# A change to a kernel

A Trainium2 kernel in Tile for eight cores. Each change is traced through the code before it is run; then its result is given, and at the end why.

## The inputs

From the reference program:

~~~python
kernel_name = 'mk_seq_postln_d1_jaxref_r4_d93ed7'
~~~

The reference program's inputs, by name, type and shape, before any split over the cores:

~~~text
L0_attn_x: bfloat16 [2, 2048, 256]
L0_attn_w_dw: bfloat16 [256, 3]
L0_attn_w_pw: bfloat16 [256, 256]
L0_attn_w_qkv: bfloat16 [768, 256]
L0_attn_w_o: bfloat16 [256, 256]
L0_attn_w_gate: bfloat16 [256, 256]
L0_attn_b_gate: bfloat16 [256]
L0_attn_ln_g: bfloat16 [256]
L0_attn_ln_b: bfloat16 [256]
L0_attn_w_moe_gate: bfloat16 [4, 256]
L0_attn_w1: bfloat16 [4, 1024, 256]
L0_attn_b1: bfloat16 [4, 1024]
L0_attn_w2: bfloat16 [4, 256, 1024]
L0_attn_b2: bfloat16 [4, 256]
L0_ffn_W_router: bfloat16 [256, 8]
L0_ffn_b_router: bfloat16 [8]
L0_ffn_W1: bfloat16 [8, 256, 1024]
L0_ffn_b1: bfloat16 [8, 1024]
L0_ffn_W2: bfloat16 [8, 1024, 256]
L0_ffn_b2: bfloat16 [8, 256]
~~~

## The kernel

This version passes the check below. Parts that the changes do not touch are left out, as marked.

~~~python
import numpy as np
import ml_dtypes
import concourse.bass as bass
from concourse import mybir
from concourse.libnrt import PhysicalAddress, logical_to_physical_core_id
from concourse.kernels.custom_comms.operand import get_peer_info
BF = mybir.dt.bfloat16
F32 = mybir.dt.float32
I32 = mybir.dt.int32
U32 = mybir.dt.uint32
ACT = mybir.ActivationFunctionType
ALU = mybir.AluOpType
AX = mybir.AxisListType
ENGT = mybir.EngineType
NOSYNC = mybir.DependencyInfo(mybir.DependencyClass.NoSync, mybir.DependencyReason.DATA)
ALL8 = [list(range(8))]
NPBF = ml_dtypes.bfloat16
T = 512
NB = 4
D = 256
HB = 2
HT = 256
def input_shard_spec():
    return {
        "L0_attn_w1": (("core_a", "core_b"), "hbm", None),
        "L0_attn_w2": (("core_a", "core_b"), None, "hbm"),
    }
def _tables():
# ... lines 29 to 35 left out
    cs = np.zeros((4, 128, 2, T), np.float32)
# ... lines 37 to 44 left out
    ident = np.eye(128)
    z = np.zeros((128, 128))
    rot = np.zeros((128, 128))
# ... lines 48 to 51 left out
    con1 = np.concatenate(
        [np.tile(causal, (1, 4)), np.tile((causal - 1) * 1e30, (1, 4)), bd, bd], axis=1
# ... lines 54 to 65 left out
    even = ((d // 16) % 2 == 0).astype(np.float32)
    conf = np.concatenate([ident, np.arange(8)[None, :].repeat(128, 0)], axis=1).astype(np.float32)
    pc = np.zeros((8, 128, 12), np.float32)
# ... lines 69 to 76 left out
def _peer(arm, q):
    ph = logical_to_physical_core_id(arm.logical - arm.logical % 8 + q, arm.node_id_4)
    return PhysicalAddress.from_phys(ph, node_id=arm.node_id_4)
def _engines(src, dst):
    return bin(get_peer_info(src, dst).peer_dma_mask).count("1")
def kernel(tc, ins, outs):
    from contextlib import ExitStack
    with ExitStack() as es:
        _body(tc, ins, outs, es)
def _body(tc, ins, outs, es):
    from contextlib import ExitStack
    nc = tc.nc
    V, S, G, PE = nc.vector, nc.scalar, nc.gpsimd, nc.tensor
# ... lines 90 to 98 left out
    ps = es.enter_context(tc.psum_pool(name="ps", bufs=1))
    def ct(shape, dt, name, tag=None):
        return cp.tile(shape, dt, name=name, tag=tag or name)
    def wt(shape, dt, name, tag=None, bufs=2):
        return wk.tile(shape, dt, name=name, tag=tag or name, bufs=bufs)
    def pmm(shape, dt=F32):
        return ps.tile(shape, dt, name="mm", tag="mm", bufs=3)
    turns = {"tr": 0, "acc": 0}
    def pone(name, i, shape, dt=F32):
        return ps.tile(shape, dt, name=name + str(i), tag=name + str(i), bufs=1)
    def ptr(shape, dt=BF):
        turns["tr"] ^= 1
        return pone("tr", turns["tr"], shape, dt)
    def pacc(shape, dt=F32):
        turns["acc"] ^= 1
        return pone("acc", turns["acc"], shape, dt)
    def pfa(shape, dt=F32):
        return ps.tile(shape, dt, name="fa", tag="fa", bufs=1)
    def behind(m, first):
        tc.add_manual_dep(m.ins, first.ins.name, NOSYNC, reason="first write of the bank")
# ... lines 119 to 121 left out
    nc.scalar.dma_start(out=idt[:], in_=id_d[:, :])
    x_tok = ct([128, NB, D], BF, "x_tok")
    nc.sync.dma_start(out=x_tok[:], in_=x[bass.ds(pid * T, T), :].rearrange("(b p) d -> p b d", p=128))
    wpn = ct([128, 2, D], BF, "wpn")
# ... lines 126 to 131 left out
    nc.scalar.dma_start(out=wqn[:], in_=ins["L0_attn_w_qkv"].rearrange("(b p) d -> p b d", p=128))
    pc = ct([128, 12], F32, "pc")
    nc.sync.dma_start(out=pc[:], in_=pc_d[bass.ds(pid * 128, 128), :])
    w1s = ct([128, 4, D], BF, "w1s")
    nc.sync.dma_start(out=w1s[:], in_=ins["L0_attn_w1"].rearrange("a (b p) d -> p (a b) d", p=128))
    cs = ct([128, 2, T], BF, "cs")
    nc.sync.dma_start(out=cs[:].rearrange("p a t -> p (a t)"), in_=cs_d[bass.ds((pid % 4) * 128, 128), :])
    w2s = ct([128, 2, 512], BF, "w2s")
    nc.sync.dma_start(out=w2s[:], in_=ins["L0_attn_w2"].rearrange("a (k p) f -> p (a k) f", p=128))
    con1 = ct([128, 1296], BF, "con1")
    nc.sync.dma_start(out=con1[:], in_=con1_d[:, :])
    won = ct([128, 2, D], BF, "won")
    nc.sync.dma_start(out=won[:], in_=ins["L0_attn_w_o"].rearrange("(b p) d -> p b d", p=128))
    wgn = ct([128, 2, D], BF, "wgn")
    nc.sync.dma_start(out=wgn[:], in_=ins["L0_attn_w_gate"].rearrange("(b p) d -> p b d", p=128))
    bg = ct([128, D], BF, "bg")
    G.memset(bg[:], 0.0)
# ... lines 149 to 169 left out
    nc.sync.dma_start(out=br_b[:], in_=ins["L0_ffn_b_router"].rearrange("(a d) -> a d", a=1).to_broadcast([128, 8]))
    ident = idt[:, 0:128]
    rot = idt[:, 128:256]
    cmask = con1[:, 0:512]
    negm = con1[:, 512:1024]
# ... lines 175 to 182 left out
    iota8 = conf[:, 128:136]
    hm0, hm1 = pc[:, 0:1], pc[:, 1:2]
    even, odd = pc[:, 2:3], pc[:, 3:4]
    rmask = pc[:, 4:12]
    zbf = ct([128, 512], BF, "zbf")
    V.memset(zbf[:], 0.0)
    nhalf = ct([128, 2], F32, "nhalf")
    V.memset(nhalf[:], -0.5)
    va = ct([128, NB, 16, 17], BF, "va")
    G.memset(va[:].rearrange("p b h m -> p (b h m)"), 1.0)
    manual = ExitStack()
    manual.enter_context(tc.manual_schedule(engines={ENGT.PE, ENGT.Activation, ENGT.DVE}))
    wdf = ct([128, 2, 3], F32, "wdf")
    wpd = ct([128, 3, 2, D], BF, "wpd")
    wqT = ct([128, 2, 768], BF, "wqT", "wqT")
    wrT = ct([128, 2, 512], BF, "wrT")
    xT = ct([128, 2, 515], BF, "xT", "xT")
    x1T = ct([128, 2, 513], BF, "x1T")
    wsh = ct([128, 2, 1024], BF, "wsh")
    W8a = ct([128, 8, 1024], BF, "W8a")
    W8b = ct([128, 8, 1024], BF, "W8b")
    qT = ct([128, 2, T], BF, "qT", "qT")
    kT = ct([128, 2, T], BF, "kT")
    kTm = ct([128, 2, 2, T], BF, "kTm", "kTm")
    kt = ct([128, NB, D], BF, "kt", "kt")
    snd = ct([128, 34], F32, "snd")
    rcv = ct([128, 8, 34], F32, "rcv")
    woT = ct([128, 2, D], BF, "woT")
    wgT = ct([128, 2, D], BF, "wgT")
    vc = ct([128, 128], F32, "vc")
    wmg = ct([128, 2, 4], BF, "wmg")
    wr = ct([128, 2, 8], F32, "wr")
    br = ct([128, 8], F32, "br")
    wheel = [0]
    def bank(shape, dt=F32):
        wheel[0] += 1
        return (pmm, pmm, pmm, ptr, ptr)[wheel[0] % 5](shape, dt)
    def keep(n):
        w = pfa([128, 512])
        for _ in range(n):
            PE.matmul(w[:], zbf[:, 0:128], zbf[:], start=True, stop=True)
    keep(10)
    V.tensor_copy(wdf[:], wdw[:])
    pw = [ptr([128, 2, 128]) for _ in range(2)]
    for k in range(2):
        for b in range(2):
            PE.transpose(pw[k][:, b, :], wpn[:, b, k * 128 : k * 128 + 128], ident)
    px = [pmm([128, NB, 128], BF) for _ in range(2)]
    for k in range(2):
        for b in range(NB):
            PE.transpose(px[k][:, b, :], x_tok[:, b, k * 128 : k * 128 + 128], ident)
    ph = pmm([128, 2, 4], BF)
    for k in range(2):
        PE.transpose(ph[:, k, 0:3], x_h[0:3, k * 128 : k * 128 + 128], ident[0:3, 0:3])
    for j in range(3):
        V.tensor_scalar(wpd[:, j, 0, :], pw[0][:].rearrange("p b t -> p (b t)"), wdf[:, 0, j : j + 1], None, ALU.mult)
        S.activation(wpd[:, j, 1, :], pw[1][:].rearrange("p b t -> p (b t)"), ACT.Copy, scale=wdf[:, 1, j : j + 1])
    V.tensor_copy(xT[:, 0, 3:515], px[0][:].rearrange("p b t -> p (b t)"))
    S.copy(xT[:, 1, 3:515], px[1][:].rearrange("p b t -> p (b t)"))
    V.tensor_scalar(xT[:, :, 0:3], ph[:, :, 0:3], hm0, None, ALU.mult)
    def qkw(which, mat, bank_):
        lo = which * 2
        tp = bank_([128, 2, 2, 128], F32)
        for k in range(2):
            for b in range(2):
                PE.matmul(tp[:, k, b, :], wqn[:, lo + b, k * 128 : k * 128 + 128], mat, start=True, stop=True)
        return tp
    def qkw_e(which, dst, tp, eng):
        lo = which * 2
        eng(dst[:, :, lo * 128 : lo * 128 + 256], tp[:].rearrange("p k b t -> p k (b t)"))
    keep(3)
    k0, k1 = qkw(1, ident, pacc), qkw(1, rot, pacc)
    qkw_e(1, wqT, k0, V.tensor_copy)
    qkw_e(1, wrT, k1, S.copy)
    keep(2)
    def share(i):
        tp = [ptr([128, 512]) for _ in range(2)]
        for h in range(2):
            for u in range(4):
                if i == 0:
                    src = w1s[:, u, h * 128 : h * 128 + 128]
                else:
                    fb, k = divmod(h * 4 + u, 2)
                    src = w2s[:, k, fb * 128 : fb * 128 + 128]
                PE.transpose(tp[h][:, u * 128 : u * 128 + 128], src, ident)
        return tp
    def share_e(i, tp):
        V.tensor_copy(wsh[:, i, 0:512], tp[0][:])
        S.copy(wsh[:, i, 512:1024], tp[1][:])
    def share_send(i):
        dst = (W8a, W8b)[i]
        with tc.collective(replica_groups=ALL8, shared_outs=[dst[:]], sems=1) as cc:
            inc = cc.remote_dma_broadcast_einops(dst[:], wsh[:, i, :], remote_sem=cc.sems[0], repeat="R p f -> S p R f")
            cc.wait_inc(cc.sems[0], inc, acquire=[dst[:]])
    def conv(c0, n, m):
        p_ = pmm([128, 257])
        for k in range(2):
            for j in range(3):
                PE.matmul(p_[:, 0:n], wpd[:, j, k, m * 128 : m * 128 + 128], xT[:, k, c0 + j : c0 + j + n], start=(k == 0 and j == 0), stop=False)
        PE.matmul(p_[:, 0:n], ident, xT[:, m, c0 + 2 : c0 + 2 + n], start=False, stop=True)
        (S.copy if m == 0 else V.tensor_copy)(x1T[:, m, c0 : c0 + n], p_[:, 0:n])
    conv(0, 257, 0)
    sh0 = share(0)
    share_e(0, sh0)
    share_send(0)
    conv(0, 257, 1)
    conv(257, 256, 0)
    conv(257, 256, 1)
    def proj(which, c, mat, bank_):
        off = which * 256 + c * 128
        p_ = bank_([128, T], F32)
        for k in range(2):
            PE.matmul(p_[:], mat[:, k, off : off + 128], x1T[:, k, 1:513], start=(k == 0), stop=(k == 1))
        return p_
    def rope(pp, dst, between):
        t0, t1, z, p1c, zp, ez = {}, {}, {}, {}, {}, {}
        for c in range(2):
            t0[c] = wt([128, T], BF, "rp0", None, 4)
            V.tensor_tensor(t0[c][:], pp[c, 0][:], cs[:, 0, :], ALU.mult)
            p1c[c] = wt([128, T], BF, "rp1", None, 3)
            S.copy(p1c[c][:], pp[c, 1][:])
        for c in range(2):
            t1[c] = wt([128, T], BF, "rpt")
            V.tensor_tensor(t1[c][:], p1c[c][:], cs[:, 1, :], ALU.mult)
            z[c] = wt([128, T], BF, "rpz")
            V.tensor_tensor(z[c][:], t0[c][:], t1[c][:], ALU.add)
        between()
        for c in range(2):
            zm = wt([128, T], BF, "rpm")
            V.tensor_scalar(zm[:], z[c][:], 0.0, None, ALU.min)
            zp[c] = wt([128, T], BF, "rpp")
            S.activation(zp[c][:], z[c][:], ACT.Relu)
            ez[c] = wt([128, T], BF, "rpe")
            S.activation(ez[c][:], zm[:], ACT.Exp)
        for c in range(2):
            V.tensor_tensor(dst[:, c, :], zp[c][:], ez[c][:], ALU.add)
    pk = {}
    pk[0, 0], pk[0, 1] = proj(1, 0, wqT, pmm), proj(1, 0, wrT, pmm)
    pk[1, 0], pk[1, 1] = proj(1, 1, wqT, pmm), proj(1, 1, wrT, pacc)
    v0 = qkw(2, ident, pacc)
    qkw_e(2, wqT, v0, S.copy)
    pv = []
    for h in range(2):
        p_ = ptr([128, 2, D], F32)
        for i in range(2):
            b = h * 2 + i
            for k in range(2):
                PE.matmul(p_[:, i, :], x1T[:, k, 1 + b * 128 : 129 + b * 128], wqT[:, k, 512:768], start=(k == 0), stop=(k == 1))
        pv.append(p_)
    rope(pk, kT, lambda: None)
    for h in range(2):
        S.copy(va[:, h * 2 : h * 2 + 2, :, 0:16], pv[h][:].rearrange("p b (h m) -> p b h m", m=16))
    q0, q1 = qkw(0, ident, pacc), qkw(0, rot, pacc)
    qkw_e(0, wqT, q0, V.tensor_copy)
    qkw_e(0, wrT, q1, S.copy)
    h1c = wt([128, 2], F32, "h1c")
    V.tensor_scalar(h1c[:], x1T[:, :, 0], hm0, None, ALU.mult)
    V.scalar_tensor_tensor(x1T[:, :, 0], x1T[:, :, 1], hm1, h1c[:], ALU.mult, ALU.add)
    for c in range(2):
        G.tensor_scalar(kTm[:, 0, c, :], kT[:, c, :], even, None, ALU.mult)
        G.tensor_scalar(kTm[:, 1, c, :], kT[:, c, :], odd, None, ALU.mult)
    tk = [ptr([128, 2, 2, 128]) for _ in range(2)]
    for h in range(2):
        for i in range(2):
            for c in range(2):
                PE.transpose(tk[h][:, i, c, :], kT[:, c, (h * 2 + i) * 128 : (h * 2 + i) * 128 + 128], ident)
    V.tensor_copy(kt[:, 0:2].rearrange("p b d -> p (b d)"), tk[0][:].rearrange("p b c t -> p (b c t)"))
    S.copy(kt[:, 2:4].rearrange("p b d -> p (b d)"), tk[1][:].rearrange("p b c t -> p (b c t)"))
    pq = {}
    pq[0, 0], pq[0, 1] = proj(0, 0, wqT, pmm), proj(0, 0, wrT, pmm)
    def state(n):
        p_ = pacc([128, 2, 136])
        for c in range(2):
            for b in range(n):
                PE.matmul(p_[:, c, :], kt[:, b, c * 128 : c * 128 + 128], va[:, b, c * 8 : c * 8 + 8, :].rearrange("p h m -> p (h m)"), start=(b == 0), stop=(b == n - 1))
        return p_
    p_ = state(NB)
    stm = wt([128, 272], F32, "stm", bufs=1)
    V.tensor_tensor(stm[:], p_[:].rearrange("p c f -> p (c f)"), bd2, ALU.mult)
    V.tensor_reduce(snd[:].rearrange("p (c m) -> p c m", c=2), stm[:].rearrange("p (c h m) -> p c m h", c=2, m=17), AX.X, ALU.add)
    with tc.collective(replica_groups=ALL8, shared_outs=[rcv[:]], sems=1) as cc:
        inc = cc.remote_dma_broadcast_einops(rcv[:], snd[:], remote_sem=cc.sems[0], repeat="R p f -> S p R f")
        cc.wait_inc(cc.sems[0], inc, acquire=[rcv[:]])
    pq[1, 0], pq[1, 1] = proj(0, 1, wqT, pmm), proj(0, 1, wrT, pacc)
    sl = ct([128, 3, 272], BF, "sl", "wqn")
    def prefix(j):
        p_ = state(j + 1)
        V.tensor_tensor(sl[:, j, :], p_[:].rearrange("p c f -> p (c f)"), bd2, ALU.mult)
    rope(pq, qT, lambda: None)
    sh1 = share(1)
    share_e(1, sh1)
    share_send(1)
    prefix(0)
    for src, dst, sc in ((wgn, wgT, 1.0), (won, woT, 0.5)):
        tp = ptr([128, 2, 2, 128])
        for k in range(2):
            for b in range(2):
                PE.transpose(tp[:, k, b, :], src[:, b, k * 128 : k * 128 + 128], ident)
        S.activation(dst[:].rearrange("p k e -> p (k e)"), tp[:].rearrange("p k b t -> p (k b t)"), ACT.Copy, scale=sc)
    dT = ct([128, 2, T], BF, "dT", "w1s")
    G.tensor_tensor(dT[:], x1T[:, :, 1:513], x1T[:, :, 0:512], ALU.subtract)
    gate = ct([128, NB, D], BF, "gate", "w2s")
    def gates_(h):
        p_ = pfa([128, 2, D])
        for i in range(2):
            b = h * 2 + i
            for k in range(2):
                PE.matmul(p_[:, i, :], dT[:, k, b * 128 : b * 128 + 128], wgT[:, k, :], start=(k == 0), stop=False)
            PE.matmul(p_[:, i, :], ones_r0, bg[:], start=False, stop=True)
        S.activation(gate[:, h * 2 : h * 2 + 2, :].rearrange("p b d -> p (b d)"), p_[:].rearrange("p b d -> p (b d)"), ACT.Tanh, scale=0.5)
    x2 = ct([128, NB, D], F32, "x2")
    tp = ptr([128, 128])
    PE.transpose(tp[:], vr[:], ident)
    S.copy(vc[:], tp[:])
    S.copy(wmg[:], tp[:, 116:124].rearrange("p (e k) -> p k e", k=2))
    G.tensor_copy(wr[:], wr_b[:])
    G.tensor_copy(br[:], br_b[:])
    hT = ct([128, 2, T], BF, "hT", "xT")
    gw = ct([128, NB, 4], F32, "gw")
    acc = ct([128, NB, D], F32, "acc")
    gwp = ct([128, NB, 128], BF, "gwp")
    G.memset(gwp[:].rearrange("p b e -> p (b e)"), 0.0)
    def rstd(mv, n):
        rs = wt([128, n], F32, "brs%d" % n)
        V.tensor_scalar(rs[:], mv, 1e-5, None, ALU.add)
        G.tensor_tensor(rs[:], rs[:], nhalf[:, 0:n], ALU.pow)
        return rs
    def stats(mv, src):
        st = wt([128, 6], F32, "bst")
        V.bn_stats(st[:], src)
        V.bn_aggr(mv, st[:])
    A = {}
    def hold(n):
        for _ in range(n):
            yield
    def blk(b):
        return slice(b * 128, b * 128 + 128)
    def scores(b, groups, bank, soft):
        bs = blk(b)
        if ("sT", b) not in A:
            A["sT", b] = wt([128, 4, 512], BF, "sT", "st4", 4)
        sT = A["sT", b]
        P_ = {i: bank([128, 4, 128], F32) for i in groups}
        for i in groups:
            if i in soft:
                PE.matmul(P_[i][:].rearrange("p a t -> p (a t)"), ident, negm, start=True, stop=False, skip_group_check=True)
        for i in groups:
            for c in range(2):
                for j in range(2):
                    PE.matmul(P_[i][:, c * 2 + j, :], kTm[32 * i : 32 * i + 32, j, c, bs], qT[32 * i : 32 * i + 32, c, bs], start=i not in soft, stop=True, skip_group_check=True)
        for i in groups:
            p_ = P_[i][:].rearrange("p a t -> p (a t)")
            if i in soft:
                S.activation(sT[:, i, :], p_, ACT.Relu)
            else:
                V.tensor_tensor(sT[:, i, :], p_, cmask, ALU.mult)
    sp = ct([128, 272], BF, "sp")
    def before():
        rw = wt([128, 8, 34], F32, "stm", bufs=1)
        V.tensor_tensor(rw[:], rcv[:], rmask.unsqueeze(2).to_broadcast([128, 8, 34]), ALU.mult)
        pre = wt([128, 34], F32, "pre")
        V.tensor_reduce(pre[:], rw[:].rearrange("p r m -> p m r"), AX.X, ALU.add)
        for c in range(2):
            V.tensor_tensor(
                sp[:, c * 136 : c * 136 + 136].rearrange("p (h m) -> p h m", m=17),
                bd2[:, 0:136].rearrange("p (h m) -> p h m", m=17),
                pre[:, c * 17 : c * 17 + 17].unsqueeze(1).to_broadcast([128, 8, 17]),
                ALU.mult,
            )
    w1f = ct([128, 16, 1024], BF, "w1f")
# ... lines 453 to 458 left out
    def values(b, bank):
        bs = blk(b)
        sT = A["sT", b]
        av = bank([128, 272], F32)
        first = PE.matmul(av[:], ident, zbf[:, 0:272], start=True, stop=False, skip_group_check=True)
        if b > 0:
            for c in range(2):
                PE.matmul(av[:, c * 136 : c * 136 + 136], qT[:, c, bs], sl[:, b - 1, c * 136 : c * 136 + 136], start=False, stop=False, skip_group_check=True)
        for i in range(4):
            for c in range(2):
                for j in range(2):
                    h = c * 8 + i * 2 + j
                    PE.matmul(av[:, h * 17 : h * 17 + 17], sT[:, i, (c * 2 + j) * 128 : (c * 2 + j) * 128 + 128], va[:, b, h, :], start=False, stop=False, skip_group_check=True)
        for c in range(2):
            PE.matmul(av[:, c * 136 : c * 136 + 136], qT[:, c, bs], sp[:, c * 136 : c * 136 + 136], start=False, stop=(c == 1), skip_group_check=True)
        A["av", b] = av
    def divide(b):
        avv = A["av", b][:].rearrange("p (h m) -> p h m", m=17)
        rd = wt([128, 16], F32, "rd")
        V.tensor_scalar(rd[:], avv[:, :, 16], 1e-6, None, ALU.add)
        V.reciprocal(rd[:], rd[:])
        at = wt([128, 16, 16], BF, "at")
        V.tensor_tensor(at[:], avv[:, :, 0:16], rd[:].unsqueeze(2).to_broadcast([128, 16, 16]), ALU.mult)
        A["at", b] = at
    def turn_at(b):
        at = A["at", b]
        tp = ptr([128, 2, 128])
        for k in range(2):
            PE.transpose(tp[:, k, :], at[:].rearrange("p h m -> p (h m)")[:, k * 128 : k * 128 + 128], ident)
        A["ap", b] = tp
    def turned_at(b, copy):
        aT = wt([128, 2, 128], BF, "aT")
        copy(aT[:], A["ap", b][:])
        A["aT", b] = aT
    def project(b, bank):
        aT = A["aT", b]
        po = bank([128, 2, D], F32)
        for k in range(2):
            PE.matmul(po[:, 1, k * 128 : k * 128 + 128], x1T[:, k, 1 + b * 128 : 129 + b * 128], ident, start=True, stop=True, skip_group_check=True)
        for k in range(2):
            PE.matmul(po[:, 0, :], aT[:, k, :], woT[:, k, :], start=(k == 0), stop=(k == 1), skip_group_check=True)
        A["po", b] = po
    def residual(hf, part):
        b0 = hf * HB
        if part == 0:
            A["go"] = [wt([128, D], F32, "go", "rpz") for _ in range(2)]
            A["mv", hf] = wt([128, 2, 2], F32, "bmv")
            A["st"] = [wt([128, 6], F32, "bst") for _ in range(2)]
        for i in range(2):
            b = b0 + i
            po, go, st = A["po", b], A["go"][i], A["st"][i]
            if part == 0:
                V.scalar_tensor_tensor(go[:], gate[:, b, :], 1.0, po[:, 0, :], ALU.add, ALU.mult)
            elif part == 1:
                V.tensor_tensor(x2[:, b, :], go[:], po[:, 1, :], ALU.add)
            elif part == 2:
                V.bn_stats(st[:], x2[:, b, :])
            else:
                V.bn_aggr(A["mv", hf][:, i, :], st[:])
    def scale(hf):
        mv = A["mv", hf]
        rs = rstd(mv[:, :, 1], 2)
        nb = wt([128, 2], F32, "nb")
        V.scalar_tensor_tensor(nb[:], mv[:, :, 0], -1.0, rs[:], ALU.mult, ALU.mult)
        A["rs", hf], A["nb", hf] = rs, nb
    def hidden(b, eng):
        hf, i = divmod(b, 2)
        rs, nb = A["rs", hf], A["nb", hf]
        xh = wt([128, D], BF, "xh")
        if eng is S:
            S.activation(xh[:], x2[:, b, :], ACT.Identity, bias=nb[:, i : i + 1], scale=rs[:, i : i + 1])
        else:
            V.tensor_scalar(xh[:], x2[:, b, :], rs[:, i : i + 1], nb[:, i : i + 1], ALU.mult, ALU.add)
        A["xh", b] = xh
    def hidden_t(b):
        xh = A["xh", b]
        tp = ptr([128, 2, 128])
        for k in range(2):
            PE.transpose(tp[:, k, :], xh[:, k * 128 : k * 128 + 128], ident)
        A["xp", b] = tp
    def hidden_e(b, eng):
        bs, tp = blk(b), A["xp", b]
        for k in range(2):
            if eng is S:
                S.activation(hT[:, k, bs], tp[:, k, :], ACT.Identity, bias=vc[:, 114 + k : 115 + k], scale=vc[:, 112 + k : 113 + k])
            else:
                V.tensor_scalar(hT[:, k, bs], tp[:, k, :], vc[:, 112 + k : 113 + k], vc[:, 114 + k : 115 + k], ALU.mult, ALU.add)
    def gating(hf):
        b0 = hf * HB
        bb = slice(b0, b0 + 2)
        lp = pfa([128, 2, 4], F32)
        for i in range(2):
            for k in range(2):
                PE.matmul(lp[:, i, :], hT[:, k, (b0 + i) * 128 : (b0 + i) * 128 + 128], wmg[:, k, :], start=(k == 0), stop=(k == 1))
        yield
        mx = wt([128, 2], F32, "mx")
        V.tensor_reduce(mx[:], lp[:], AX.X, ALU.max)
        lg = wt([128, 2, 4], F32, "lg")
        V.tensor_tensor(lg[:], lp[:], mx[:].unsqueeze(2).to_broadcast([128, 2, 4]), ALU.subtract)
        yield from hold(3)
        th = wt([128, 2, 4], F32, "th")
        S.activation(th[:], lg[:], ACT.Tanh, scale=0.5)
        yield from hold(2)
        de = wt([128, 2, 4], F32, "de")
        V.tensor_scalar(de[:], th[:], -1.0, 1.0, ALU.mult, ALU.add)
        V.reciprocal(de[:], de[:])
        ex = wt([128, 2, 4], F32, "ex")
        V.scalar_tensor_tensor(ex[:], th[:], 1.0, de[:], ALU.add, ALU.mult)
        yield
        sm = wt([128, 2], F32, "sm")
        V.tensor_reduce(sm[:], ex[:], AX.X, ALU.add)
        V.reciprocal(sm[:], sm[:])
        V.tensor_tensor(gw[:, bb, :], ex[:], sm[:].unsqueeze(2).to_broadcast([128, 2, 4]), ALU.mult)
        V.tensor_copy(gwp[:, bb, 0:4], gw[:, bb, :])
        yield from hold(8)
        tp = pfa([128, 2, 128], BF)
        for i in range(2):
            PE.transpose(tp[:, i, :], gwp[:, b0 + i, :], ident)
        yield
        gT = wt([128, 2, 128], BF, "gT")
        V.tensor_copy(gT[:], tp[:])
        yield from hold(4)
        p_ = pfa([128, 2, D])
        for i in range(2):
            PE.matmul(p_[:, i, :], gT[:, i, :], b2a[:], start=True, stop=False)
            PE.matmul(p_[:, i, :], ident, x_tok[:, b0 + i, :], start=False, stop=True)
        yield
        for i in range(2):
            V.tensor_tensor(acc[:, b0 + i, :], p_[:, i, :], x2[:, b0 + i, :], ALU.add)
            yield
    def tail():
        divide(2)
        yield
        scores(3, (0, 1), ptr, ())
        yield from hold(7)
        scores(3, (2, 3), ptr, ())
        yield from hold(7)
        values(3, ptr)
        turn_at(2)
        yield
        turned_at(2, V.tensor_copy)
        divide(3)
        yield from hold(5)
        turn_at(3)
        yield
        turned_at(3, V.tensor_copy)
        yield
        project(2, ptr)
        yield from hold(2)
        project(3, ptr)
        yield
        for part in range(4):
            residual(1, part)
            yield from hold(2)
        scale(1)
        yield from hold(10)
        hidden(2, V)
        hidden(3, V)
        yield from hold(4)
        hidden_t(2)
        yield
        hidden_e(2, V)
        yield
        hidden_t(3)
        yield
        hidden_e(3, V)
        yield from hold(4)
    H = {}
    def moe_up(m, c):
        hf, e = divmod(m, 4)
        t0 = hf * HT
        if c == 0:
            H[m] = wt([128, 8, HT], BF, "hid", "st4", 4)
        hid = H[m]
        p_ = pmm([128, 2, HT])
        for u in range(2):
            fb = c * 2 + u
            R, fi = 2 * e + fb // 4, fb % 4
            for k in range(2):
                PE.matmul(p_[:, u, :], W8a[:, R, k * 512 + fi * 128 : k * 512 + fi * 128 + 128], hT[:, k, t0 : t0 + HT], start=(k == 0), stop=(k == 1))
        for u in range(2):
            fb = c * 2 + u
            S.activation(hid[:, fb, :], p_[:, u, :], ACT.Silu, bias=vc[:, e * 8 + fb : e * 8 + fb + 1])
    def moe_down(m, c):
        hf, e = divmod(m, 4)
        if c == 0:
            H["y", m] = pacc([128, 2, D])
        hid, y = H[m], H["y", m]
        i = c // 2
# ... lines 648 to 654 left out
    def moe_acc(m, i):
        hf, e = divmod(m, 4)
        b = hf * HB + i
        V.scalar_tensor_tensor(acc[:, b, :], H["y", m][:, i, :], gw[:, b, e : e + 1], acc[:, b, :], ALU.mult, ALU.add)
    x3 = ct([128, NB, D], F32, "x3", "kTm")
    x3b = ct([128, NB, D], BF, "x3b", "qT")
    wgt = ct([128, NB, 8], F32, "wgt")
    mine = ct([128, NB, D], BF, "mine", "kt")
    ENG = {"P": (PE, ENGT.PE), "A": (S, ENGT.Activation), "V": (V, ENGT.DVE)}
    yTs = ct([128, 3, 2, HT], BF, "yTs", "wqT")
    G.memset(yTs[:].rearrange("p i a b -> p (i a b)"), 0.0)
    TW = ct([128, 2, 2, 8, 2], BF, "TW")
# ... lines 667 to 669 left out
    for key, (eng, _) in ENG.items():
# ... lines 671 to 676 left out
        regs[key] = (one, two, st)
    def normed(hf, dst, lag):
        b0 = hf * HB
        mv = wt([128, 2, 2], F32, "bmv2")
        for i in range(2):
            stats(mv[:, i, :], acc[:, b0 + i, :])
            yield
        rs = rstd(mv[:, :, 1], 2)
        yield from hold(3 + 4 * lag)
        for i in range(2):
            V.tensor_scalar(dst[:, b0 + i, :], acc[:, b0 + i, :], mv[:, i, 0:1], rs[:, i : i + 1], ALU.subtract, ALU.mult)
            yield
    def route(hf, q, bank):
# ... lines 690 to 705 left out
        yield from hold(1 + 2 * lag)
        x3Tf = wt([128, 2, 2, 128], F32, "x3Tf", "rpt")
        S.copy(x3Tf[:].rearrange("p a b c -> p (a b c)"), tpf[:].rearrange("p a b c -> p (a b c)"))
        yield from hold(2 + 2 * lag)
        lp = bank([128, 2, 8], F32)
# ... lines 711 to 741 left out
        M = wt([128, 2, 8], BF, "M")
# ... lines 743 to 781 left out
    def onehot(i, half=None):
        q, e = Q[i // 8], i % 8
        if half != 1:
            q["P", e] = wt([128, 2, HT], BF, "P", "rp0", 4)
        P = q["P", e]
        for tb in (0, 1) if half is None else (half,):
            V.tensor_scalar(P[:, tb, :], iota1, q["r1"][:, tb, e : e + 1], None, ALU.is_equal)
    def gather_x(i):
        q, e = Q[i // 8], i % 8
        n1 = q["sh"]["P"][e][0]
        b0, P = q["hf"] * HB, q["P", e]
        xp = pone("tr", 0, [128, 2, HT])
        for k in range(2):
            for tb in range(2):
                PE.matmul(xp[:, k, :].shape_from_register(n1), x3b[:, b0 + tb, k * 128 : k * 128 + 128], P[:, tb, :].shape_from_register(n1), start=(tb == 0), stop=(tb == 1))
        xe = wt([128, 2, HT], BF, "xe", "rp1", 3)
        n2 = q["sh"]["A"][e][1]
        S.activation(xe[:].shape_from_register(n2), xp[:].shape_from_register(n2), ACT.Copy)
        q["xe", e] = xe
    def gather_t(i):
        q, e = Q[i // 8], i % 8
        P = q["P", e]
        twp = pone("tr" if i == 0 else "acc", 1, [128, 2, 2])
        for sb in range(2):
            for tb in range(2):
                PE.matmul(twp[:, sb, :], P[:, tb, sb * 128 : sb * 128 + 128], TW[:, q["hf"], tb, e, :], start=(tb == 0), stop=(tb == 1))
        q["tw", e] = twp
    def slots(i):
        q, e = Q[i // 8], i % 8
        tw = wt([128, 2, 2], F32, "tw", None, 3)
        S.copy(tw[:], q["tw", e][:])
        q["tw", e] = tw
    def scatter(i):
        q, e = Q[i // 8], i % 8
        tw = q["tw", e]
        PT = wt([128, HT], BF, "PT", None, 4)
        V.tensor_scalar(PT[:], iota1, tw[:, 0, 0:1], tw[:, 0, 1:2], ALU.is_equal, ALU.mult)
        PT2 = wt([128, HT], BF, "PT2", None, 4)
        G.tensor_scalar(PT2[:], iota1, tw[:, 1, 0:1], tw[:, 1, 1:2], ALU.is_equal, ALU.mult)
        q["PT", e] = (PT, PT2)
    def up(i, c):
# ... lines 823 to 829 left out
        hid = q["hid", e]
        p_ = pmm([128, 2, HT])
        for u in range(2):
            fb = c * 2 + u
            for k in range(2):
                PE.matmul(p_[:, u, :].shape_from_register(n1["P"]), w1f[:, e * 2 + k, fb * 128 : fb * 128 + 128], xe[:, k, :].shape_from_register(n1["P"]), start=(k == 0), stop=(k == 1))
        for u in range(2):
            fb = c * 2 + u
            bias = vc[:, 32 + e * 8 + fb : 33 + e * 8 + fb]
            if c in on_act:
                S.activation(hid[:, fb, :].shape_from_register(n1["A"]), p_[:, u, :].shape_from_register(n1["A"]), ACT.Relu, bias=bias)
            else:
                V.tensor_scalar(hid[:, fb, :].shape_from_register(n1["V"]), p_[:, u, :].shape_from_register(n1["V"]), bias, 0.0, ALU.add, ALU.max)
    def down(i, c):
        q, e = Q[i // 8], i % 8
# ... lines 845 to 848 left out
        if c == 0:
            q["yp", e] = pone("acc", 0, [128, 2, HT])
        yp = q["yp", e]
        k = c // 2
# ... lines 853 to 857 left out
    def turn(i):
        q, e = Q[i // 8], i % 8
        n2 = q["sh"]["P"][e][1]
        yT = yTs[:, e % 3]
        ys = pone("tr", 1, [128, 2, 2, 128])
        for k in range(2):
            PE.matmul(ys[:, 0, k, :], yT[:, k, 0:128], ident, start=True, stop=True)
        for k in range(2):
            PE.matmul(ys[:, 1].shape_from_register(n2), yT[:, k, 128:256], id0[:, 128 - 128 * k : 384 - 128 * k].rearrange("p (a s) -> p a s", a=2).shape_from_register(n2), start=(k == 0), stop=(k == 1))
        q["ys", e] = ys
    def turned(i):
        q, e = Q[i // 8], i % 8
        n2 = q["sh"]["V"][e][1]
        ys = q["ys", e]
        yb = wt([128, 2, 2, 128], BF, "yb", "rpm", 2)
        S.copy(yb[:, 0], ys[:, 0])
        V.tensor_copy(yb[:, 1].shape_from_register(n2), ys[:, 1].shape_from_register(n2))
        q["yb", e] = yb
    def comb(i):
# ... lines 877 to 880 left out
        if e == 0:
            q["fa"] = pfa([128, 2, D])
            first = PE.matmul(q["fa"][:, 0, :], q["wT"][:, 0, :], b2f[:], start=True, stop=False, skip_group_check=True)
            behind(PE.matmul(q["fa"][:, 1, :], q["wT"][:, 1, :], b2f[:], start=False, stop=False, skip_group_check=True), first)
        fa = q["fa"]
        for tb in range(2):
            PE.matmul(fa[:, tb, :], PT[:, tb * 128 : tb * 128 + 128], yb[:, 0].rearrange("p a s -> p (a s)"), start=False, stop=False, skip_group_check=True)
            PE.matmul(fa[:, tb, :].rearrange("p (a s) -> p a s", a=2).shape_from_register(n2), PT2[:, tb * 128 : tb * 128 + 128], yb[:, 1].shape_from_register(n2), start=False, stop=(e == 7), skip_group_check=True)
    allo = W8a[:].rearrange("p r (b d) -> p r b d", b=NB)
    orow = outs[0].rearrange("b (r c p) d -> p (b r) c d", r=4, c=NB, p=128)
    def finish(q):
        hf, fa = q["hf"], q["fa"]
        b0 = hf * HB
        for tb in range(2):
            V.tensor_tensor(acc[:, b0 + tb, :], fa[:, tb, :], x3[:, b0 + tb, :], ALU.add)
            yield
        yield from normed(hf, mine, 1)
# ... lines 898 to 906 left out
                    cc.remote_dma(allo[:, r, bb], mine[:, bb], remote_sem=cc.sems[0], pid=me.peer_pid, routing_id=me.peer_routing_id, dma_engine_mask=me.peer_dma_mask)
                else:
                    cc.wait_entry_barrier(synchronizes=[allo[:, :, bb]])
                    cc.wait_inc(cc.sems[0], sum(_engines(_peer(arm, q_), arm.pa) for q_ in range(1, 8)), acquire=[allo[:, :, bb]])
        for c in range(b0, b0 + 2):
            nc.sync.dma_start(out=orow[:, :, c, :], in_=allo[:, :, c])
    Q = {0: {}, 1: {}}
    side, gates = [], []
    def slot(n=1):
        for _ in range(n):
            for line in (side, gates):
                if line and next(line[0], line) is line:
                    line.pop(0)
    def drain():
        while side or gates:
            slot()
    def at(f, i, *a):
        if 0 <= i < 16:
            f(i, *a)
    scores(0, (0, 1, 2, 3), bank, (1, 2, 3))
    before()
    scores(1, (0, 1, 2, 3), bank, (1, 2, 3))
    values(0, pacc)
    divide(0)
    prefix(1)
    values(1, pacc)
    divide(1)
    gates_(0)
    turn_at(0)
    turned_at(0, S.copy)
    turn_at(1)
    turned_at(1, S.copy)
    warm = wt([128, 1], F32, "warm")
    S.activation(warm[:], pc[:, 0:1], ACT.Silu)
    scores(2, (0, 1), ptr, (0, 1))
    project(0, pmm)
    project(1, pmm)
    for part in range(4):
        residual(0, part)
    gates_(1)
    scores(2, (2, 3), ptr, (2, 3))
    prefix(2)
    scale(0)
    hidden(0, V)
    hidden(1, V)
    keep(5)
    hidden_t(0)
    hidden_t(1)
    hidden_e(0, V)
    hidden_e(1, V)
    keep(3)
    values(2, pacc)
    turns["acc"] = 1
    gates.append(gating(0))
    side.append(tail())
    for m in range(-1, 8):
        if m == 3:
            while side:
                slot()
            gates.append(gating(1))
        if m == 4:
            side.append(route(0, Q[0], ptr))
        for c in range(4):
            if m + 1 < 8:
                moe_up(m + 1, c)
                slot(2 if m < 2 else 1)
            if m == 6 and c == 3:
                drain()
                onehot(0)
            if m == 7:
# ... lines 977 to 987 left out
            if m >= 0:
                moe_down(m, c)
                slot(2 if m < 2 or m == 3 else 1)
    up(0, 3)
    slots(0)
    onehot(2)
    side.append(route(1, Q[1], pmm))
    for i in range(0, 18):
        for c in range(4):
# ... lines 997 to 1023 left out
~~~

## The check

Each version is built for the chip and then run in the instruction-level simulator with its race detector on. The run must end, and the outputs must be finite and agree with the reference within bounds. A version can fail by a data race, a semaphore race, a deadlock, NaN or inf, wrong values, a read of memory that it has not written, or a refusal by the build. The simulator fills memory that was never written with NaN and refuses most reads of bytes that still belong to an earlier tile. Tile gives a tile its slot at its first write; tiles of one tag take their slots in the order in which the code first writes them, while other ready work may be reordered; a deadlock over slots is found when the kernel is built.

## Change 1, to the kernel above

~~~diff
--- before.py
+++ after.py
@@ -221,6 +221,8 @@
         w = pfa([128, 512])
         for _ in range(n):
             PE.matmul(w[:], zbf[:, 0:128], zbf[:], start=True, stop=True)
+    warm = wt([128, 1], F32, "warm")
+    S.activation(warm[:], nhalf[:, 0:1], ACT.Exp)
     keep(10)
     V.tensor_copy(wdf[:], wdw[:])
     pw = [ptr([128, 2, 128]) for _ in range(2)]
@@ -240,9 +242,8 @@
     V.tensor_copy(xT[:, 0, 3:515], px[0][:].rearrange("p b t -> p (b t)"))
     S.copy(xT[:, 1, 3:515], px[1][:].rearrange("p b t -> p (b t)"))
     V.tensor_scalar(xT[:, :, 0:3], ph[:, :, 0:3], hm0, None, ALU.mult)
-    def qkw(which, mat, bank_):
+    def qkw(which, mat, tp):
         lo = which * 2
-        tp = bank_([128, 2, 2, 128], F32)
         for k in range(2):
             for b in range(2):
                 PE.matmul(tp[:, k, b, :], wqn[:, lo + b, k * 128 : k * 128 + 128], mat, start=True, stop=True)
@@ -250,13 +251,16 @@
     def qkw_e(which, dst, tp, eng):
         lo = which * 2
         eng(dst[:, :, lo * 128 : lo * 128 + 256], tp[:].rearrange("p k b t -> p k (b t)"))
+    def sq(name, i):
+        return pone(name, i, [128, 2, 2, 128])
     keep(3)
-    k0, k1 = qkw(1, ident, pacc), qkw(1, rot, pacc)
+    k0 = qkw(1, ident, sq("acc", 0))
+    k1 = qkw(1, rot, sq("acc", 1))
     qkw_e(1, wqT, k0, V.tensor_copy)
     qkw_e(1, wrT, k1, S.copy)
-    keep(2)
-    def share(i):
-        tp = [ptr([128, 512]) for _ in range(2)]
+    v0 = qkw(2, ident, pfa([128, 2, 2, 128]))
+    qkw_e(2, wqT, v0, V.tensor_copy)
+    def share(i, tp):
         for h in range(2):
             for u in range(4):
                 if i == 0:
@@ -265,10 +269,6 @@
                     fb, k = divmod(h * 4 + u, 2)
                     src = w2s[:, k, fb * 128 : fb * 128 + 128]
                 PE.transpose(tp[h][:, u * 128 : u * 128 + 128], src, ident)
-        return tp
-    def share_e(i, tp):
-        V.tensor_copy(wsh[:, i, 0:512], tp[0][:])
-        S.copy(wsh[:, i, 512:1024], tp[1][:])
     def share_send(i):
         dst = (W8a, W8b)[i]
         with tc.collective(replica_groups=ALL8, shared_outs=[dst[:]], sems=1) as cc:
@@ -282,105 +282,119 @@
         PE.matmul(p_[:, 0:n], ident, xT[:, m, c0 + 2 : c0 + 2 + n], start=False, stop=True)
         (S.copy if m == 0 else V.tensor_copy)(x1T[:, m, c0 : c0 + n], p_[:, 0:n])
     conv(0, 257, 0)
-    sh0 = share(0)
-    share_e(0, sh0)
+    q0 = qkw(0, ident, sq("tr", 0))
+    q1 = qkw(0, rot, sq("tr", 1))
+    qkw_e(0, wqT, q0, V.tensor_copy)
+    qkw_e(0, wrT, q1, S.copy)
+    conv(0, 257, 1)
+    s0 = [pone("acc", h, [128, 512], BF) for h in range(2)]
+    share(0, s0)
+    V.tensor_copy(wsh[:, 0, 0:512], s0[0][:])
+    S.copy(wsh[:, 0, 512:1024], s0[1][:])
     share_send(0)
-    conv(0, 257, 1)
     conv(257, 256, 0)
     conv(257, 256, 1)
-    def proj(which, c, mat, bank_):
+    def proj(which, c, mat, p_):
         off = which * 256 + c * 128
-        p_ = bank_([128, T], F32)
         for k in range(2):
             PE.matmul(p_[:], mat[:, k, off : off + 128], x1T[:, k, 1:513], start=(k == 0), stop=(k == 1))
         return p_
-    def rope(pp, dst, between):
-        t0, t1, z, p1c, zp, ez = {}, {}, {}, {}, {}, {}
-        for c in range(2):
-            t0[c] = wt([128, T], BF, "rp0", None, 4)
-            V.tensor_tensor(t0[c][:], pp[c, 0][:], cs[:, 0, :], ALU.mult)
-            p1c[c] = wt([128, T], BF, "rp1", None, 3)
-            S.copy(p1c[c][:], pp[c, 1][:])
-        for c in range(2):
-            t1[c] = wt([128, T], BF, "rpt")
-            V.tensor_tensor(t1[c][:], p1c[c][:], cs[:, 1, :], ALU.mult)
-            z[c] = wt([128, T], BF, "rpz")
-            V.tensor_tensor(z[c][:], t0[c][:], t1[c][:], ALU.add)
-        between()
-        for c in range(2):
-            zm = wt([128, T], BF, "rpm")
-            V.tensor_scalar(zm[:], z[c][:], 0.0, None, ALU.min)
-            zp[c] = wt([128, T], BF, "rpp")
-            S.activation(zp[c][:], z[c][:], ACT.Relu)
-            ez[c] = wt([128, T], BF, "rpe")
-            S.activation(ez[c][:], zm[:], ACT.Exp)
-        for c in range(2):
-            V.tensor_tensor(dst[:, c, :], zp[c][:], ez[c][:], ALU.add)
-    pk = {}
-    pk[0, 0], pk[0, 1] = proj(1, 0, wqT, pmm), proj(1, 0, wrT, pmm)
-    pk[1, 0], pk[1, 1] = proj(1, 1, wqT, pmm), proj(1, 1, wrT, pacc)
-    v0 = qkw(2, ident, pacc)
-    qkw_e(2, wqT, v0, S.copy)
+    def rope_t0(R, c):
+        R["t0", c] = wt([128, T], BF, "rp0", None, 4)
+        V.tensor_tensor(R["t0", c][:], R["p", c, 0][:], cs[:, 0, :], ALU.mult)
+    def rope_p1(R, c):
+        R["p1", c] = wt([128, T], BF, "rp1", None, 3)
+        S.copy(R["p1", c][:], R["p", c, 1][:])
+    def rope_z(R, c):
+        t1 = wt([128, T], BF, "rpt")
+        V.tensor_tensor(t1[:], R["p1", c][:], cs[:, 1, :], ALU.mult)
+        z = R["z", c] = wt([128, T], BF, "rpz")
+        V.tensor_tensor(z[:], R["t0", c][:], t1[:], ALU.add)
+        zm = wt([128, T], BF, "rpm")
+        V.tensor_scalar(zm[:], z[:], 0.0, None, ALU.min)
+        R["e", c] = wt([128, T], BF, "rpe")
+        S.activation(R["e", c][:], zm[:], ACT.Exp)
+    def rope_phi(R, c, dst):
+        V.scalar_tensor_tensor(dst[:, c, :], R["z", c][:], 0.0, R["e", c][:], ALU.max, ALU.add)
+    K_, Q_ = {}, {}
+    K_["p", 0, 0] = proj(1, 0, wqT, pmm([128, T]))
+    K_["p", 0, 1] = proj(1, 0, wrT, pmm([128, T]))
+    K_["p", 1, 0] = proj(1, 1, wqT, pmm([128, T]))
+    K_["p", 1, 1] = proj(1, 1, wrT, pone("acc", 1, [128, T]))
     pv = []
     for h in range(2):
-        p_ = ptr([128, 2, D], F32)
+        p_ = pone("tr", h, [128, 2, D])
         for i in range(2):
             b = h * 2 + i
             for k in range(2):
                 PE.matmul(p_[:, i, :], x1T[:, k, 1 + b * 128 : 129 + b * 128], wqT[:, k, 512:768], start=(k == 0), stop=(k == 1))
         pv.append(p_)
-    rope(pk, kT, lambda: None)
-    for h in range(2):
-        S.copy(va[:, h * 2 : h * 2 + 2, :, 0:16], pv[h][:].rearrange("p b (h m) -> p b h m", m=16))
-    q0, q1 = qkw(0, ident, pacc), qkw(0, rot, pacc)
-    qkw_e(0, wqT, q0, V.tensor_copy)
-    qkw_e(0, wrT, q1, S.copy)
+    for c in range(2):
+        rope_t0(K_, c)
+        rope_p1(K_, c)
+    Q_["p", 0, 0] = proj(0, 0, wqT, pmm([128, T]))
+    Q_["p", 0, 1] = proj(0, 0, wrT, pmm([128, T]))
+    Q_["p", 1, 0] = proj(0, 1, wqT, pmm([128, T]))
+    Q_["p", 1, 1] = proj(0, 1, wrT, pone("acc", 0, [128, T]))
+    s1 = [pfa([128, 512], BF), pone("acc", 1, [128, 512], BF)]
+    share(1, s1)
+    for c in range(2):
+        rope_z(K_, c)
+        S.copy(va[:, c * 2 : c * 2 + 2, :, 0:16], pv[c][:].rearrange("p b (h m) -> p b h m", m=16))
     h1c = wt([128, 2], F32, "h1c")
     V.tensor_scalar(h1c[:], x1T[:, :, 0], hm0, None, ALU.mult)
     V.scalar_tensor_tensor(x1T[:, :, 0], x1T[:, :, 1], hm1, h1c[:], ALU.mult, ALU.add)
-    for c in range(2):
-        G.tensor_scalar(kTm[:, 0, c, :], kT[:, c, :], even, None, ALU.mult)
-        G.tensor_scalar(kTm[:, 1, c, :], kT[:, c, :], odd, None, ALU.mult)
-    tk = [ptr([128, 2, 2, 128]) for _ in range(2)]
+    dT = ct([128, 2, T], BF, "dT", "w1s")
+    G.tensor_tensor(dT[:], x1T[:, :, 1:513], x1T[:, :, 0:512], ALU.subtract)
+    rope_phi(K_, 0, kT)
+    rope_t0(Q_, 0)
+    rope_phi(K_, 1, kT)
+    keep(4)
+    tk = [pone("tr", h, [128, 2, 2, 128], BF) for h in range(2)]
     for h in range(2):
         for i in range(2):
             for c in range(2):
                 PE.transpose(tk[h][:, i, c, :], kT[:, c, (h * 2 + i) * 128 : (h * 2 + i) * 128 + 128], ident)
     V.tensor_copy(kt[:, 0:2].rearrange("p b d -> p (b d)"), tk[0][:].rearrange("p b c t -> p (b c t)"))
     S.copy(kt[:, 2:4].rearrange("p b d -> p (b d)"), tk[1][:].rearrange("p b c t -> p (b c t)"))
-    pq = {}
-    pq[0, 0], pq[0, 1] = proj(0, 0, wqT, pmm), proj(0, 0, wrT, pmm)
-    def state(n):
-        p_ = pacc([128, 2, 136])
+    def state(n, p_):
         for c in range(2):
             for b in range(n):
                 PE.matmul(p_[:, c, :], kt[:, b, c * 128 : c * 128 + 128], va[:, b, c * 8 : c * 8 + 8, :].rearrange("p h m -> p (h m)"), start=(b == 0), stop=(b == n - 1))
         return p_
-    p_ = state(NB)
+    rope_p1(Q_, 0)
+    rope_t0(Q_, 1)
+    rope_p1(Q_, 1)
+    S.copy(wsh[:, 1, 0:512], s1[0][:])
+    S.copy(wsh[:, 1, 512:1024], s1[1][:])
+    p_ = state(NB, pone("tr", 0, [128, 2, 136]))
     stm = wt([128, 272], F32, "stm", bufs=1)
     V.tensor_tensor(stm[:], p_[:].rearrange("p c f -> p (c f)"), bd2, ALU.mult)
     V.tensor_reduce(snd[:].rearrange("p (c m) -> p c m", c=2), stm[:].rearrange("p (c h m) -> p c m h", c=2, m=17), AX.X, ALU.add)
     with tc.collective(replica_groups=ALL8, shared_outs=[rcv[:]], sems=1) as cc:
         inc = cc.remote_dma_broadcast_einops(rcv[:], snd[:], remote_sem=cc.sems[0], repeat="R p f -> S p R f")
         cc.wait_inc(cc.sems[0], inc, acquire=[rcv[:]])
-    pq[1, 0], pq[1, 1] = proj(0, 1, wqT, pmm), proj(0, 1, wrT, pacc)
+    share_send(1)
     sl = ct([128, 3, 272], BF, "sl", "wqn")
-    def prefix(j):
-        p_ = state(j + 1)
+    def prefix(j, p_):
+        state(j + 1, p_)
         V.tensor_tensor(sl[:, j, :], p_[:].rearrange("p c f -> p (c f)"), bd2, ALU.mult)
-    rope(pq, qT, lambda: None)
-    sh1 = share(1)
-    share_e(1, sh1)
-    share_send(1)
-    prefix(0)
-    for src, dst, sc in ((wgn, wgT, 1.0), (won, woT, 0.5)):
-        tp = ptr([128, 2, 2, 128])
+    wT = [pone("tr", 1, [128, 2, 2, 128], BF), pone("acc", 1, [128, 2, 2, 128], BF)]
+    for src, tp in ((wgn, wT[0]), (won, wT[1])):
         for k in range(2):
             for b in range(2):
                 PE.transpose(tp[:, k, b, :], src[:, b, k * 128 : k * 128 + 128], ident)
+    for c in range(2):
+        G.tensor_scalar(kTm[:, 1, c, :], kT[:, c, :], odd, None, ALU.mult)
+    rope_z(Q_, 0)
+    rope_z(Q_, 1)
+    V.tensor_scalar(kTm[:, 0, 0, :], kT[:, 0, :], even, None, ALU.mult)
+    rope_phi(Q_, 0, qT)
+    V.tensor_scalar(kTm[:, 0, 1, :], kT[:, 1, :], even, None, ALU.mult)
+    rope_phi(Q_, 1, qT)
+    for tp, dst, sc in ((wT[0], wgT, 1.0), (wT[1], woT, 0.5)):
         S.activation(dst[:].rearrange("p k e -> p (k e)"), tp[:].rearrange("p k b t -> p (k b t)"), ACT.Copy, scale=sc)
-    dT = ct([128, 2, T], BF, "dT", "w1s")
-    G.tensor_tensor(dT[:], x1T[:, :, 1:513], x1T[:, :, 0:512], ALU.subtract)
+    keep(8)
     gate = ct([128, NB, D], BF, "gate", "w2s")
     def gates_(h):
         p_ = pfa([128, 2, D])
@@ -391,7 +405,7 @@
             PE.matmul(p_[:, i, :], ones_r0, bg[:], start=False, stop=True)
         S.activation(gate[:, h * 2 : h * 2 + 2, :].rearrange("p b d -> p (b d)"), p_[:].rearrange("p b d -> p (b d)"), ACT.Tanh, scale=0.5)
     x2 = ct([128, NB, D], F32, "x2")
-    tp = ptr([128, 128])
+    tp = pone("tr", 1, [128, 128], BF)
     PE.transpose(tp[:], vr[:], ident)
     S.copy(vc[:], tp[:])
     S.copy(wmg[:], tp[:, 116:124].rearrange("p (e k) -> p k e", k=2))
@@ -588,6 +602,7 @@
             yield
     def tail():
         divide(2)
+        prefix(2, pfa([128, 2, 136]))
         yield
         scores(3, (0, 1), ptr, ())
         yield from hold(7)
@@ -928,27 +943,26 @@
     scores(1, (0, 1, 2, 3), bank, (1, 2, 3))
     values(0, pacc)
     divide(0)
-    prefix(1)
+    prefix(0, pone("acc", turns["acc"] ^ 1, [128, 2, 136]))
     values(1, pacc)
     divide(1)
-    gates_(0)
     turn_at(0)
     turned_at(0, S.copy)
+    gates_(0)
     turn_at(1)
     turned_at(1, S.copy)
-    warm = wt([128, 1], F32, "warm")
-    S.activation(warm[:], pc[:, 0:1], ACT.Silu)
-    scores(2, (0, 1), ptr, (0, 1))
     project(0, pmm)
     project(1, pmm)
+    S.activation(warm[:], pc[:, 0:1], ACT.Silu)
     for part in range(4):
         residual(0, part)
-    gates_(1)
-    scores(2, (2, 3), ptr, (2, 3))
-    prefix(2)
+    scores(2, (0, 1), ptr, (0, 1))
     scale(0)
     hidden(0, V)
     hidden(1, V)
+    gates_(1)
+    scores(2, (2, 3), ptr, (2, 3))
+    prefix(1, pacc([128, 2, 136]))
     keep(5)
     hidden_t(0)
     hidden_t(1)
~~~

### Trace

1. Hunks in order.
   - A `warm` tile and an Exp on `nhalf[:, 0:1]` are added before `keep(10)`.
   - `qkw` now takes its PSUM tile; `sq` makes squares in acc/tr banks.
   - `v0` moves early into tag `fa`; `share` takes its tiles.
   - `q0`, `q1` move to tr0, tr1; `s0` goes in acc0, acc1.
   - `rope` splits into `rope_t0`, `rope_p1`, `rope_z`, `rope_phi`. All Q projections and `s1` (tags `fa`, acc1) are issued early, and a `keep(4)` is added before `tk`.
   - `dT` moves earlier; `state`/`prefix` take a tile; `share_send(1)` follows the state collective; `wT` uses tr1, acc1; part of `kTm` moves to V; `keep(8)` is added.
   - The `vr` turn uses tr1. `prefix(2)` goes into `tail` on `fa`; `prefix(0)`, `prefix(1)`, `gates_`, `scores(2)` and the Silu warm are reordered.

2. Does the early Exp read unwritten bytes? `V.memset(nhalf[:], -0.5)` stands before the manual schedule, and Tile orders the read after it. The later Silu rewrites the same `warm` tile, whose old value nobody needs. Both forms are legal on ScalarE. Closed.

3. First PSUM trips. `k0` in acc0 is read by V, `k1` in acc1 by S. `v0` takes `fa` after `keep(3)`, whose tile has only PE writers, so it frees once those matmuls finish. `v0` is read by V at once. `q0`, `q1` take tr0, tr1 after `pw`, which the `wpd` loop has read. `s0` takes acc0 and acc1 after `k0`, `k1` were copied, and is itself copied before `share_send(0)`. `share(0, s0)` transposes bf16 into bf16 tiles of 1 KiB per partition, within a bank. These chains all point backwards in each queue.

4. K and Q projections. Tag `mm` has three slots: K(0,0), K(0,1), K(1,0). Q(0,0), Q(0,1) and Q(1,0) wait for V's `rope_t0(K_, 0)`, S's `rope_p1(K_, 0)` and V's `rope_t0(K_, 1)` to free the slots; those reads precede the Q matmuls in the code and depend on no later matmul. K(1,1) holds acc1, freed by `rope_p1(K_, 1)`. Q(1,1) takes acc0 after V's copy of `s0[0]`. No cycle so far.

5. SBUF tags of the rope. `rp0` has 4 slots for K0, K1, Q0, Q1. `rp1` has 3, so Q's second tile waits for `rope_z(K_, 0)`, which V has earlier. `rpz`, `rpe`, `rpm` have 2 each; Q's first needs K's released by `rope_phi` or by the Exp, both earlier. `R["e", c]` is written by S before `rope_phi` reads it. The new phi, max(z,0)+exp(min(z,0)), equals the old sum. Closed.

6. Where is `s1` released? `s1 = [pfa([128, 512], BF), pone("acc", 1, [128, 512], BF)]`, written by `share(1, s1)`. Tag `fa` has `bufs=1`. The readers are `S.copy(wsh[:, 1, 0:512], s1[0][:])` and the acc1 copy, and both stand far lower: after `keep(4)`, after the `tk` transposes, after `S.copy(kt[:, 2:4]...)`, after `rope_p1(Q_, 0)` and `rope_p1(Q_, 1)`.

7. What does `keep(4)` want? Its line is `w = pfa([128, 512])`, tag `fa`, one slot. Its first write is a PE matmul, which needs the slot given back by `s1[0]`. A tile is released only after all its accessors, so the matmul needs S's copy of `s1[0]` to have run.

8. Can S reach that copy first? `tc.manual_schedule(engines={PE, Activation, DVE})` keeps these three engines in the order written, and the Trainium skill's PSUM page gives ScalarE a strict FIFO queue. S's order after `share(1)` is: va copies and Exps of `rope_z(K_)`, then `S.copy(kt[:, 2:4], tk[1])`, then the Q copies, then `s1[0]`. The kt copy reads `tk[1]`, which the PE transposes write. On the PE those come after `keep(4)`: order is `share(1)`, `keep(4)`, `tk` transposes, `state(NB)`.

9. Joining the edges: the first matmul of `keep(4)` waits for S's copy of `s1[0]`; that copy stands behind S's copy of `tk[1]`; that copy needs the tk transposes; those stand behind `keep(4)` on the PE. Four edges close a ring. Could another slot break it? `fa` has one buffer and no other tag serves `pfa`. Could the scheduler lift the `s1[0]` copy over the kt copy? S is in the manual set. Nothing printed opens the ring, and it does not depend on data or timing.

10. Are the other `fa` trips sound? `keep(8)` follows the `s1[0]` copy in the text. `gates_(0)` is read by its Tanh before `gates_(1)` writes. `prefix(2, pfa(...))` in `tail` is read by V in the same slice, before `gating(0)` takes `fa` for `lp`, because `slot` steps `side` first. Those point backwards.

11. Prefix reads: `values(1)` reads `sl[:, 0]` after `prefix(0)`, `values(2)` reads `sl[:, 1]` after `prefix(1)`, `values(3)` reads `sl[:, 2]` after the tail's `prefix(2)`. The acc turns: `values(0)` acc1, `prefix(0)` acc0, `values(1)` acc0, `prefix(1)` acc1, `values(2)` acc0, and `turns["acc"] = 1` puts the first `moe_down` on acc0, after `divide(2)`. Consistent.

12. Moved names: `dT` takes `w1s` after `share(0)` read it; `gate` takes `w2s` after `share(1)`; `wT[1]` takes acc1 after the `s1[1]` copy. `kTm` on V and G writes disjoint planes. No second fault shows.

13. Weighing: the one fault found is the slot ring at `keep(4)`, certain on every schedule and met when the build allocates slots, ahead of any value being computed. The forecast is a deadlock found at build time.

Verdict before the run: it deadlocks (chance of passing: 4 in 100).

### Result

The version deadlocked.

~~~text
concourse.bass_interp.DeadlockException: Deadlock detected!
Tile fa_392 (needed by I-393, InstMatmult from kernel.py::223) is waiting for a slot of tag 'fa' (without tag= or offset=, a tile's tag is its name) of pool 'ps' (bufs=1); all of that tag's slots are held by fa_355.
If the tiles on a line above must be live at the same time, raise bufs= for their tag or give some of them another tag.
Core 0, ins I-394, InstMatmult from kernel.py::223 deadlocked waiting for instruction I-393, InstMatmult from kernel.py::223 to start in instruction I-394
Core 0, ins I-395, InstMatmult from kernel.py::223 deadlocked waiting for instruction I-394, InstMatmult from kernel.py::223 to start in instruction I-395
Core 0, ins I-399, InstMatmult from kernel.py::357 deadlocked waiting for instruction I-396, InstMatmult from kernel.py::223 to start in instruction I-399
Core 0, ins I-400, InstMatmult from kernel.py::357 deadlocked waiting for instruction I-399, InstMatmult from kernel.py::357 to start in instruction I-400
Core 0, ins I-401, InstMatmult from kernel.py::357 deadlocked waiting for instruction I-399, InstMatmult from kernel.py::357 to start in instruction I-401
Core 0, ins I-402, InstMatmult from kernel.py::357 deadlocked waiting for instruction I-399, InstMatmult from kernels/tile_own_e
~~~

## Trying a fix

Steps 6 to 9 found this fault. `fa_392` is the `w` of `keep(4)`, `fa_355` is `s1[0]`, and I-399, queued behind I-396, is the first `tk` transpose. The message is cut. While `s1[0]` and `keep(4)` share the one slot of tag `fa`, the copy of `s1[0]` must precede `keep(4)` and ScalarE's `tk[1]` copy.

~~~diff
--- before.py
+++ after.py
@@ -350,4 +350,5 @@
     rope_t0(Q_, 0)
     rope_phi(K_, 1, kT)
+    S.copy(wsh[:, 1, 0:512], s1[0][:])
     keep(4)
     tk = [pone("tr", h, [128, 2, 2, 128], BF) for h in range(2)]
@@ -366,5 +367,4 @@
     rope_t0(Q_, 1)
     rope_p1(Q_, 1)
-    S.copy(wsh[:, 1, 0:512], s1[0][:])
     S.copy(wsh[:, 1, 512:1024], s1[1][:])
     p_ = state(NB, pone("tr", 0, [128, 2, 136]))
~~~

The copy now waits only for `share(1, s1)`, which stands before `keep(4)` on the PE, so `fa` comes free without the `tk` transposes. ScalarE's earlier Exps need only V's `rope_z` work. `s1[1]` stays in acc1 until its own copy, ahead of `wT[1]`. No tile or byte is added. The remaining risk is a second fault behind the ring, possibly in left-out lines, since the parity of `turns["tr"]` changed; the printed uses look sound. Chance of passing: 86 in 100.

The patched version passed the check.

The pass confirms that freeing `fa` before `keep(4)` ends the ring and that the check finds no second fault behind it; the patched version was not run on a chip. The patch cures the fault for the check. It gives up the late place of the `s1[0]` copy, now ahead of ScalarE's `tk[1]` copy. "must precede" is too strong for the `tk[1]` copy: `keep(4)` could instead stand below the old `s1[0]` copy, which then stays behind the `tk[1]` copy.

## Why change 1 failed

The rule is that Tile takes a slot back only after all accessors of the tile that holds it, and the code gives tag `fa` one slot (`bufs=1`). A copy that frees the slot therefore may not wait, through its engine's order, for work queued behind the next user of that tag.

In the earlier passing kernel `share` used `ptr` and `share_e` copied its tiles at once, so `keep` never met an open `fa` share.

On a chip. The build stops while the instructions are being ordered, so no program exists and nothing reaches a chip.

The trace in hindsight. Steps 6 to 9 decided it and hold. The failing message shows only the PE side; the ScalarE half in step 8 rests on reading `tc.manual_schedule` as holding the written order, and the pass after moving just that copy agrees with it. The failing build stopped before steps 10 to 12 could be tested. Apart from the moved `s1[0]` copy, which step 10 names, the patched version leaves the lines they treat as they were and passes, so the check found no fault there either.

To carry over. When a change parks a tile in a one-slot tag and moves its copy lower, look for every helper between the two that takes the same tag, and check whether the copy's engine must first wait for work queued behind that helper.
